# A change to a kernel

A Trainium2 kernel in raw Bass. Each change is traced through the code before it is run; then its result is given, and at the end why.

## The inputs

From the reference program:

~~~python
kernel_name = 'mk_gnn_resnorm_d2_gnn_r8_a79f28'
~~~

The reference program's inputs, by name, type and shape:

~~~text
x: float32 [12500, 64]
src: int32 [200000]
dst: int32 [200000]
edge_attr_16: float32 [200000, 16]
edge_attr_32: float32 [200000, 32]
L0_gnn_W_node: float32 [64, 64]
L0_gnn_W_edge: float32 [16, 4]
L0_gnn_attn_src: float32 [4, 16]
L0_gnn_attn_dst: float32 [4, 16]
L0_gnn_ln_gamma: float32 [64]
L0_gnn_ln_beta: float32 [64]
L1_gnn_W1: float32 [160, 128]
L1_gnn_b1: float32 [128]
L1_gnn_W2: float32 [128, 64]
L1_gnn_b2: float32 [64]
L1_gnn_Wn: float32 [64, 64]
L1_gnn_bn: float32 [64]
~~~

## The kernel

This version passes the check below. Parts that the changes do not touch are left out, as marked.

~~~python
from contextlib import ExitStack
import concourse.bass as bass
from concourse import mybir
F32 = mybir.dt.float32
BF16 = mybir.dt.bfloat16
I32 = mybir.dt.int32
ALU = mybir.AluOpType
ACT = mybir.ActivationFunctionType
AX = mybir.AxisListType
P = 128
N, E = 12500, 200000
D, H, HD = 64, 4, 16
F16, F32E = 16, 32
HID = 128
RECV = HID + D
SLOPE, EPS_SOFTMAX, EPS_LN = 0.2, 1e-8, 1e-5
LANE = 1568
NE = P * LANE
NB = 100
NP = P * NB
NC = 10
QUADS = [(0, 4), (4, 8), (8, NC)]
NPC = NC // 2
NK = NB // NC
REAL_Q = N // NB
ROW = D + 2 * H
ZCOL, MCOL = D, D + H
# ... lines 28 to 32 left out
K1 = LANE // C1
RING1 = 4
BANK = 512
LOW = BANK - 1
HIGH = LANE - LOW
G1E = P // F32E
WEIGHT_DMAS_0, WEIGHT_DMAS_1 = 3, 9
XPARTS = 5
SPREAD = 5
TABS = 4
ZERO_COLS = 2048
NOWHERE = 1 << 20
CUT = 1000.0
def build(nc, x, xT2, src, dst, e16g, e32g, W_node2, W_nodeT2, attn2, W_edge_bd, W1e_bd, W1n, gamma, beta,
          b1, W2, b2, bn, out):
    table0 = nc.dram_tensor("table0", (NP, ROW), F32).ap()
    dst_term = nc.dram_tensor("dst_term", (NE, H), F32).ap()
    rows0 = nc.dram_tensor("rows0", (NE, ROW), F32).ap()
    table1s = nc.dram_tensor("table1s", (NP, HID), F32).ap()
    table1d = nc.dram_tensor("table1d", (NP, HID), F32).ap()
    recv_term = nc.dram_tensor("recv_term", (NE, HID), F32).ap()
    rows1 = nc.dram_tensor("rows1", (NE, HID), F32).ap()
# ... lines 55 to 64 left out
    with ExitStack() as ctx:
        ctx.enter_context(nc.allow_non_contiguous_dma(reason="one column of the small tables: a few elements"))
        def sb(name, shape, dt=F32):
            return ctx.enter_context(nc.sbuf_tensor(name, shape, dt))
        def sem(name):
            return ctx.enter_context(nc.semaphore(name))
        ps = ctx.enter_context(nc.psum_tensor("ps", [P, 8, 512], F32))
        src_idx = sb("src_idx", [P, LANE], I32)
        same = sb("same", [P, LANE])
        node_wide = sb("node_wide", [P, NB * D])
        iota_q = sb("iota_q", [P, NC, P])
        below = sb("below", [P, NC, P])
        carry_sel = sb("carry_sel", [P, NC, P])
# ... lines 78 to 82 left out
        earlier = sb("earlier", [P, P])
# ... lines 84 to 96 left out
        row_bc = sb("row_bc", [P, 3, D])
# ... lines 98 to 104 left out
        has = sb("has", [P, NB])
# ... lines 106 to 109 left out
        ends_i = sb("ends_i", [P, 4], I32)
        ends = sb("ends", [P, 6])
        k10 = sb("k10", [P, NK + 2])
        firsts = sb("firsts", [P, NK + 2])
        nexts = sb("nexts", [P, NK + 2])
        lows = sb("lows", [P, NK + 2])
        eps = sb("eps", [P, 1])
# ... lines 117 to 124 left out
        edge_terms = [sb(f"edge_terms{r}", [P, 4, P]) for r in range(4)]
        def part(arena, at, *shape):
            size = 1
            for s in shape:
                size *= s
            flat = arena[:, at:at + size]
            if len(shape) == 1:
                return flat
            if len(shape) == 2:
                return flat.rearrange("p (a b) -> p a b", b=shape[1])
            return flat.rearrange("p (a b c) -> p a b c", b=shape[1], c=shape[2])
# ... lines 136 to 145 left out
        node_arena = sb("node_arena", [P, 13120])
        dst_i = part(node_arena, 0, LANE).bitcast(I32)
        LW = LANE + 2
# ... lines 149 to 151 left out
        at = 2 * LANE + LW
# ... lines 153 to 160 left out
        RG0 = [part(node_arena, r * NC * ROW, NC, ROW) for r in range(2)]
        xc = [part(node_arena, 1440 + r * NC * D, NC, D) for r in range(2)]
        hc = [part(node_arena, 2720 + r * NC * ROW, NC, ROW) for r in range(2)]
        PSs = [part(node_arena, 4160 + r * NC * HID, NC, HID) for r in range(2)]
        PDs = [part(node_arena, 6720 + r * NC * HID, NC, HID) for r in range(2)]
        ya = part(node_arena, 9280, NC, D)
        x1c = [part(node_arena, (9920, 12456)[r], NC, D) for r in range(2)]
        sq = part(node_arena, 10560, NC, D)
        x1T = [part(node_arena, 11200 + j * P, P) for j in range(2)]
        f8 = part(node_arena, 11456, NC, 2 * H)
        e8 = part(node_arena, 11536, NC, 2 * H)
        cc = part(node_arena, 11736, NC, ROW)
        z1 = part(node_arena, 11616, NC, H)
        z2 = part(node_arena, 11656, NC, H)
        mu = part(node_arena, 11696, NC)
        var = part(node_arena, 11706, NC)
        rstd = part(node_arena, 11716, NC)
        HF = HD + 1
        F0 = [part(node_arena, r * H * HF * T0, H * HF * T0) for r in range(2)]
        F0_h = [f.rearrange("p (h d t) -> p h d t", d=HF, t=T0) for f in F0]
        ps_flat = ps[:, :, :].rearrange("p a b -> p (a b)")
        decay = ps_flat[:, 2 * BANK:2 * BANK + H * HF * T0]
        decay_h = decay.rearrange("p (h d t) -> p h d t", d=HF, t=T0)
        weight = ps[:, 7, 0:H * C0].rearrange("p (h t) -> p h t", t=C0)
# ... lines 185 to 195 left out
        FEATS = BANK // T1
        hold1 = [ps[:, r, 0:FEATS * T1] for r in range(2)]
        hold1_f = [h.rearrange("p (f t) -> p f t", t=T1) for h in hold1]
        PIECES1 = [(f * T1, min(HID, f + FEATS) * T1) for f in range(0, HID, FEATS)]
        RG1 = [part(node_arena, r * NC * HID, NC, HID) for r in range(2)]
        rgT = [part(node_arena, 6560 + j * 4 * P, 4 * P) for j in range(len(QUADS))]
        b2_part = part(node_arena, 0, NB, D)
        fin = [part(node_arena, 2560 + r * NC * D, NC, D) for r in range(2)]
        PAIRS = NB // 2
        weights_in, weights1_in = sem("weights_in"), sem("weights1_in")
# ... lines 206 to 232 left out
        end_ix_ready, rg0_in = sem("end_ix_ready"), [sem("rg0_in0"), sem("rg0_in1")]
        xh_in, node0_used = [sem("xh_in0"), sem("xh_in1")], sem("node0_used")
        sel_ready, carried, x_used = sem("sel_ready"), sem("carried"), sem("carried_used")
        cc_ready, cc_free = sem("cc_ready"), sem("cc_free")
        dvn = sem("dvn")
        e8_ready, f8_ready = sem("e8_ready"), sem("f8_ready")
        own_term, var_ready, std_ready = sem("own_term"), sem("var_ready"), sem("std_ready")
        x1_ready, x1T_mm, x1T_ready, send_mm, recv_mm = sem("x1_ready"), sem("x1T_mm"), sem("x1T_ready"), sem("send_mm"), sem("recv_mm")
        pss_out, pds_out = sem("pss_out"), sem("pds_out")
# ... lines 242 to 256 left out
        sel1_ready, rgT_mm, rgT_ready, agg_mm, agg_used = sem("sel1_ready"), sem("rgT_mm"), sem("rgT_ready"), sem("agg_mm"), sem("agg_used")
        dvf, var1_ready, std1_ready, fin_ready = sem("dvf"), sem("var1_ready"), sem("std1_ready"), sem("fin_ready")
        fin_stored = [sem("fin_stored0"), sem("fin_stored1")]
        block = ctx.enter_context(nc.Block())
        TABG = [min(3, PAIRS - 3 * g) for g in range((PAIRS + 2) // 3)]
        COLS = [(c, min(BANK, LANE + 1 - c)) for c in range(0, LANE + 1, BANK)]
# ... lines 263 to 296 left out
            def chunk0(c, slot, it):
                par = slot % 2
                for z in range(2):
                    sp.dma_start(recv_flat[:, bass.ds(c * (2 * ZERO_COLS) + z * ZERO_COLS, ZERO_COLS)],
                                 zeros[:, :]).then_inc(recv_zeroed, 16)
                sp.wait_ge(edge_mm, c + 1)
                if not (isinstance(c, int) and c + 2 >= K0):
                    sp.dma_start(edge_terms[par][:, :, :], e16g[:, bass.ds(c * 4 + 8, 4), :]).then_inc(e16_in[par], 16)
                sp.wait_ge(rows0_ready, c + 2)
                sp.dma_start(rows0_p[:, bass.ds(c * C0, C0), :], R0[par]).then_inc(rows0_stored[par], 16)
# ... lines 307 to 316 left out
            def tables(k, r):
                sp.wait_ge(pss_out, k * NPC + (NPC + 2))
                sp.dma_start(table1s_q[:, bass.ds(k * NC, NC), :], PSs[r]).then_inc(pss_stored[r], 16)
                sp.wait_ge(pds_out, k * NPC + (NPC + 2))
                sp.dma_start(table1d_q[:, bass.ds(k * NC, NC), :], PDs[r]).then_inc(pds_stored[r], 16)
            def node_rows(k, r):
                sp.wait_ge(node0_used, k + 1)
                sp.dma_start(xc[r], x_q[:, bass.ds(k * NC + 2 * NC, NC), :]).then_inc(xh_in[r], 16)
                sp.dma_start(hc[r], table0_q[:, bass.ds(k * NC + 2 * NC, NC), :]).then_inc(xh_in[r], 16)
# ... lines 326 to 339 left out
            def store1(c, r):
                sp.wait_ge(rows1_ready, c + 2)
                sp.dma_start(rows1_p[:, bass.ds(c * C1, C1), :], H1[r]).then_inc(rows1_stored[r], 16)
            def chunk1(c, s, loads=True, follows=True, stores=True):
                if follows:
                    sp.wait_ge(xf_ready, c + 1)
                    sp.dma_start(X1, recv_p[:, bass.ds(c * C1 + C1, C1), :]).then_inc(recv_in, 16)
                if loads:
                    sp.wait_ge(edge1_mm, c * 2 + 4)
                    sp.dma_start(edge_terms[s][:, :, :], e32g[:, bass.ds(c * 4 + 4 * RING1, 4), :]).then_inc(e32_in[s], 16)
                if stores:
                    store1(c - 1, 1 - s % 2)
# ... lines 352 to 358 left out
            def store_out(k, r):
                sp.wait_ge(fin_ready, k + 1)
                sp.dma_start(out_q[:, bass.ds(k * NC, NC), :], fin[r][0:REAL_Q]).then_inc(fin_stored[r], 16)
# ... lines 362 to 372 left out
        def _(pool):
# ... lines 374 to 387 left out
            pool.iota(iota_q[:, :, :], pattern=[[1, NC], [NB, P]], base=0, channel_multiplier=0,
                      allow_small_or_imprecise_dtypes=True)
            pool.iota(node_id[:, :], pattern=[[1, NB]], base=0, channel_multiplier=NB, allow_small_or_imprecise_dtypes=True)
            pool.iota(k10[:, :], pattern=[[NC, NK + 2]], base=0, channel_multiplier=0, allow_small_or_imprecise_dtypes=True)
            pool.iota(dst_hi[:, 0:1], pattern=[[0, 1]], base=0, channel_multiplier=1,
                      allow_small_or_imprecise_dtypes=True)
            pool.memset(dst_lo[:, 0:1], 0.0).then_inc(consts, 1)
# ... lines 395 to 399 left out
            def gather0(slot):
                for u in range(C0):
                    pool.indirect_dma_start(G0[slot][:, u, :], None, table0,
                                            bass.IndirectOffsetOnAxis(ap=ix[slot][:, u:u + 1], axis=0)).then_inc(gathered0[slot], 16)
# ... lines 404 to 408 left out
            def gather_columns(lo, hi):
                for t in range(lo, hi):
                    slot, u = divmod(t, C0)
                    if u == 0:
                        pool.wait_ge(ix0_ready, slot + 1)
                    pool.indirect_dma_start(G0[slot][:, u, :], None, table0,
                                            bass.IndirectOffsetOnAxis(ap=ix[slot][:, u:u + 1], axis=0)).then_inc(gathered0[slot], 16)
            def scatter_terms(lo, hi):
                for b in range(lo, hi):
                    pool.indirect_dma_start(dst_term, bass.IndirectOffsetOnAxis(ap=start_idx[:, b:b + 1], axis=0),
                                            a_dst[:, b, :], None, bounds_check=NE - 1, oob_is_err=False).then_inc(terms_scattered, 16)
# ... lines 420 to 441 left out
            def gather_last(r, rows, RG, done):
                for b in range(NC):
                    pool.indirect_dma_start(RG[r][:, b, :], None, rows,
                                            bass.IndirectOffsetOnAxis(ap=end_ix[r][:, b:b + 1], axis=0)).then_inc(done[r], 16)
            def scatter_first(r):
                for b in range(NC):
                    pool.indirect_dma_start(recv_term, bass.IndirectOffsetOnAxis(ap=start_ix[r][:, b:b + 1], axis=0),
                                            PDs[r][:, b, :], None, bounds_check=NE - 1, oob_is_err=False).then_inc(pds_scattered[r], 16)
# ... lines 450 to 478 left out
            def gather1(slot):
                for u in range(C1):
                    pool.indirect_dma_start(G1[slot][:, u, :], None, table1s,
                                            bass.IndirectOffsetOnAxis(ap=ix[slot][:, u:u + 1], axis=0)).then_inc(gathered1[slot], 16)
# ... lines 483 to 518 left out
        def _(pe):
            def mm(out_, lhsT, rhs, start=True, stop=True):
                return pe.matmul(out_, lhsT, rhs, start=start, stop=stop)
# ... lines 522 to 550 left out
            def scores(c, par, it2):
                pe.wait_ge(e16_in[par], it2 * 16 + 16)
                pe.wait_ge(edge_mm_free, c + 1)
                for g in range(4):
                    last = mm(ps[:, par, 32 * g:32 * g + 32], edge_terms[par][:, g, :], we_bd[:, :])
                last.then_inc(edge_mm, 1)
# ... lines 557 to 575 left out
            def carry(k):
                pe.wait_ge(sel_ready, k + 1)
                pe.wait_ge(cc_ready, k + 1)
                for b in range(NC):
                    last = mm(ps[:, b // 5, (b % 5) * ROW:(b % 5 + 1) * ROW], carry_sel[:, b, :], carry0[:, :])
                last.then_inc(carried, 1)
            def project(k, r, next_carry):
                def turned(g):
                    pe.transpose(ps[:, 2 + (r + g) % 2, 0:P], x1c[r][:, 2 * g:2 * g + 2, :].rearrange("p a b -> p (a b)"),
                                 ident[:, :]).then_inc(x1T_mm, 1)
                pe.wait_ge(x1_ready, k + 1)
                turned(0)
                for g in range(NPC):
                    turn = (r + g) % 2
                    if g + 1 < NPC:
                        turned(g + 1)
                    pe.wait_ge(x1T_ready, k * NPC + (g + 1))
                    pe.wait_ge(pss_out, k * NPC + (g + 1))
                    for j in range(2):
                        last = mm(ps[:, 4 + turn, j * HID:(j + 1) * HID], x1T[turn], w1n[:, j, 0:HID])
                    last.then_inc(send_mm, 1)
                    pe.wait_ge(pds_out, k * NPC + (g + 1))
                    for j in range(2):
                        o = ps[:, 6 + turn, j * RECV:(j + 1) * RECV]
                        mm(o, x1T[turn], w1n[:, j, HID:HID + RECV], True, False)
                        last = mm(o, ones3[:, :], bias_parts[:, :], False, True)
                    last.then_inc(recv_mm, 1)
                    if g == 2 and next_carry:
                        carry(k + 2)
# ... lines 605 to 632 left out
            for c in range(K1 // RING1 * RING1, K1):
                edge1(c, c % RING1, c // RING1)
            pe.wait_ge(rows1_ready, K1 + 1)
            for h in range(2):
                pe.wait_ge(half_used[h], K1 + 1)
            mm(ps[:, 0, 0:P], H1[(K1 - 1) % 2][:, C1 - 1, :], same_segT[:, :]).then_inc(carry1_mm, 1)
            pe.wait_ge(carry1_cp, 1)
            mm(ps[:, 1, 0:D], rgT[0][:, 0:P], w2[:, :]).then_inc(carry1_mm, 1)
            pe.wait_ge(carry1_cp, 2)
            def node1(k, r, it):
# ... lines 643 to 648 left out
                pe.wait_ge(sel1_ready, k + 1)
                pe.wait_ge(agg_used, k + 1)
                for n, (lo, hi) in enumerate(QUADS):
                    pe.wait_ge(rgT_ready, k * len(QUADS) + (n + 1 + len(QUADS)))
                    for b in range(lo, hi):
                        o = ps[:, 2 * r + b // 5, (b % 5) * D:(b % 5 + 1) * D]
                        mm(o, rgT[n][:, (b - lo) * P:(b - lo + 1) * P], w2[:, :], True, False)
                        last = mm(o, carry_sel[:, b, :], carry1[:, :], False, True)
                last.then_inc(agg_mm, 1)
# ... lines 658 to 661 left out
        def _(act):
            def ix_copy(slot, cols, width, ready):
                act.activation(ix[slot][:, 0:width], src_idx[:, cols], ACT.Copy).then_inc(ready, 1)
            for s in range(2):
                act.sem_inc(row_free[s], 1)
# ... lines 667 to 678 left out
            def hold(c, par):
                act.activation(hold0[par][:, :, 1:T0], same[:, bass.ds(c * C0, C0)].unsqueeze(1).to_broadcast([P, H, C0]),
                               ACT.Copy).then_inc(hold0_ready, 1)
            def turn0(c, slot, copies, holds):
                par = slot % 2
# ... lines 684 to 700 left out
                act.activation(R0[par][:, :, MCOL:ROW].rearrange("p t h -> p h t"), peak[par][:, :, 1:T0],
                               ACT.Copy).then_inc(rows0_ready, 1)
            act.wait_ge(seeds_zero, 1)
            for par in range(2):
# ... lines 705 to 713 left out
            act.activation(big_c, big_b, ACT.Exp).then_inc(carry_exp, 1)
            def root(turn, variance, std):
                act.wait_ge(variance, turn + 1)
                act.activation(rstd, var, ACT.Sqrt, bias=eps[:, 0:1], scale=1.0 / D).then_inc(std, 1)
            def carries_out(k):
                act.wait_ge(carried, k + 1)
                act.wait_ge(cc_free, k + 1)
                act.activation(cc.rearrange("p (a b) c -> p a (b c)", a=2), ps[:, 0:2, 0:5 * ROW], ACT.Copy).then_inc(cc_ready, 1)
            def project(k, r, pairs):
                def transposed(g):
                    turn = (r + g) % 2
                    act.wait_ge(x1T_mm, k * NPC + (g + 1 + NPC))
                    act.activation(x1T[turn], ps[:, 2 + turn, 0:P], ACT.Copy).then_inc(x1T_ready, 1)
                for g in pairs:
                    turn = (r + g) % 2
                    pair = slice(2 * g, 2 * g + 2)
                    if g == 0:
                        transposed(0)
                    if g + 1 < NPC:
                        transposed(g + 1)
                    act.wait_ge(send_mm, k * NPC + (g + 1))
                    act.activation(PSs[r][:, pair, :].rearrange("p b f -> p (b f)"), ps[:, 4 + turn, 0:2 * HID],
                                   ACT.Copy).then_inc(pss_out, 1)
                    bank = ps[:, 6 + turn, 0:2 * RECV].rearrange("p (b f) -> p b f", f=RECV)
                    act.wait_ge(recv_mm, k * NPC + (g + 1))
                    act.activation(PDs[r][:, pair, :], bank[:, :, 0:HID], ACT.Copy)
                    act.activation(node_wide[:, bass.ds(k * (NC * D) + 2 * g * D, 2 * D)].rearrange("p (b f) -> p b f", f=D),
                                   bank[:, :, HID:RECV], ACT.Copy).then_inc(pds_out, 1)
            def slots(k, r, it):
                act.wait_ge(pss_stored[r], it * 16 + 16)
                act.wait_ge(pds_stored[r], it * 16 + 16)
                act.wait_ge(pds_scattered[r], it * (16 * NC) + 16)
                act.reg_add(spare, spare, 1)
                act.activation(start_ix[r][:, :], start_idx[:, bass.ds(k * NC, NC)], ACT.Copy).then_inc(start_ix_ready, 1)
            def turn(k, r, it, last=False):
                act.wait_ge(e8_ready, k + 1)
                act.activation(f8, e8, ACT.Exp).then_inc(f8_ready, 1)
                if r is not None:
                    slots(k - 1, r, it)
                    project(k - 1, r, (0, 1, 2))
                root(k * 2, var_ready, std_ready)
                if not last:
                    carries_out(k + 1)
                if r is not None:
                    project(k - 1, r, (3, 4))
                root(k * 2 + 1, var_ready, std_ready)
# ... lines 760 to 769 left out
            def hold_1(c, r):
                act.activation(hold1_f[r][:, :, 1:T1], same[:, bass.ds(c * C1, C1)].unsqueeze(1).to_broadcast([P, FEATS, C1]),
                               ACT.Copy).then_inc(hold1_ready, 1)
            def recv_1(c, r):
                act.wait_ge(recv_in, c * 16 + 16)
                act.activation(F1_f[XF1[r]][:, :, 1:T1].rearrange("p f t -> p t f"), X1, ACT.Copy).then_inc(xf_ready, 1)
            def rows_1(c, r):
                act.wait_ge(scanned1, c + 2)
                act.wait_ge(rows1_stored[r], (c - r) * 8 + 16)
                act.activation(H1[r], F1_f[HF1[r]][:, :, 1:T1].rearrange("p f t -> p t f"), ACT.Copy).then_inc(rows1_ready, 1)
            def turn1(c, s, copies=True, follows=True, c_later=True):
                r = s % 2
                if follows:
                    act.wait_ge(led_x, c + 1)
                    act.wait_ge(edge1_mm, c * 2 + 2)
                    recv_1(c + 1, 1 - r)
                if c_later:
                    rows_1(c - 1, 1 - r)
                    if follows:
                        hold_1(c + 1, 1 - r)
                for h in range(2):
                    act.wait_ge(half_used[h], c + 2)
                if c_later:
                    act.wait_ge(rows1_ready, c)
                act.activation(F1_f[HF1[r]][:, :, 1:T1].rearrange("p f t -> p t f"), G1[s], ACT.Relu).then_inc(relu_done, 1)
                if copies:
                    ix_copy(s, bass.ds(c * C1 + RING1 * C1, C1), C1, ix1_ready)
# ... lines 797 to 807 left out
            def turned(k, r):
                for n, (lo, hi) in enumerate(QUADS):
                    act.wait_ge(rgT_mm, k * len(QUADS) + (n + 1))
                    act.activation(rgT[n][:, 0:(hi - lo) * P], ps[:, 4 + n, 0:(hi - lo) * P], ACT.Copy).then_inc(rgT_ready, 1)
                act.activation(end_ix[r][:, :], end_idx[:, bass.ds(k * NC + 2 * NC, NC)], ACT.Copy).then_inc(end1_ix_ready, 1)
            act.wait_ge(carry1_cp, 2)
            turned(0, 0)
# ... lines 815 to 822 left out
        def _(dve):
            done = [0]
            def link(ins):
                done[0] += 1
                ins.then_inc(dv, 1)
                dve.wait_ge(dv, done[0])
# ... lines 829 to 833 left out
            dve.sem_inc(cc_free, 1)
            for h in range(2):
                dve.sem_inc(half_used[h], 1)
            dve.sem_inc(agg_used, 2)
            dve.sem_inc(x1T_mm, NPC)
            dve.sem_inc(rgT_ready, len(QUADS))
            dve.memset(end_idx[:, NB:NB + 2 * NC], 0)
            dve.memset(peak[1][:, :, C0:T0], 0.0).then_inc(rows0_ready, 1)
            dve.wait_ge(fused_mm, 1)
            dve.tensor_copy(w0[0:D, D:ROW], ps[0:D, 7, 0:2 * H])
            dve.tensor_copy(w0[D:2 * D, ROW + D:2 * ROW], ps[D:2 * D, 7, 0:2 * H]).then_inc(fused_in, 1)
            for g, m in enumerate(TABG):
                dve.wait_ge(tab_mm, g + 1)
# ... lines 847 to 858 left out
            link(dve.memset(ends[0:1, 4:5], -1.0))
            link(tt(ends[:, 5:6], ends[:, 0:1], ends[:, 1:2], ALU.is_equal))
            link(stt(ends[:, 5:6], ends[:, 5:6], float(4 * NP), ends[:, 0:1], ALU.mult, ALU.add))
            for table, col in ((firsts, 5), (nexts, 1), (lows, 4)):
                ts(table[:, :], k10[:, :], ends[:, col:col + 1], -1.0, ALU.subtract, ALU.mult)
            link(ts(split_i, dst_i, 0xFF, None, ALU.bitwise_and))
            link(dve.tensor_copy(dst_lo[:, 1:LANE + 1], split_i))
            link(ts(split_i, dst_i, 0xFF00, None, ALU.bitwise_and))
            dve.tensor_copy(dst_hi[:, 1:LANE + 1], split_i)
            link(ts(node_half[:, :], node_id[:, :], 0.5, None, ALU.add))
            dve.sem_inc(ends_ready, 1)
            def not_before(k):
                return ts(below[:, :, :], iota_q[:, :, :], lows[:, k], None, ALU.is_ge)
            def lanes_hot(k, r):
                stt(onehot[r], iota_q[:, :, :], nexts[:, k], below[:, :, :], ALU.is_lt, ALU.mult).then_inc(onehot_ready, 1)
            link(not_before(slice(0, 1)))
            lanes_hot(slice(0, 1), 0)
            rows = [ps[:, 4 * i, :] for i in range(2)]
            STEPSC = 6
# ... lines 878 to 880 left out
                    def step(ins):
                        n[0] += 1
                        ins.then_inc(dvc, 1)
                        dve.wait_ge(dvc, it * (2 * STEPSC) + (r * STEPSC + n[0]))
# ... lines 885 to 962 left out
            def wide(ap, shape):
                return ap.to_broadcast(shape)
            STEPS_T = 5
            def turn0(c, slot, it):
# ... lines 967 to 996 left out
                dve.wait_ge(decay_ready, c + 1)
                scan(F0[par], decay, F0[par], 0.0, ALU.mult, ALU.add).then_inc(scanned0, 1)
            with dve.Fori(0, K0 // RING0) as it:
                for slot in range(RING0):
# ... lines 1001 to 1010 left out
            link(dve.tensor_reduce(mc, big_a, AX.X, ALU.max))
            tt(big_b, big_a, wide(mc.unsqueeze(2), [P, H, P]), ALU.subtract).then_inc(carry_exp, 1)
            dve.wait_ge(carry_exp, 2)
            tt(big_c, big_c, seg4, ALU.mult).then_inc(carry_ready, 1)
# ... lines 1015 to 1017 left out
            dve.tensor_copy(carry0[:, 0:MCOL], ps[:, 4, 0:MCOL])
            dve.tensor_copy(carry0[:, MCOL:ROW], mc).then_inc(carry_ready, 1)
            def choose(k, ready):
                ts(carry_sel[:, :, :], iota_q[:, :, :], firsts[:, bass.ds(k, 1)], None, ALU.is_equal).then_inc(ready, 1)
            def norm(chain, turn, variance, std):
                chain(dve.tensor_reduce(mu, ya, AX.X, ALU.add))
                chain(ts(mu, mu, 1.0 / D, None, ALU.mult))
                chain(tt(ya, ya, wide(mu.unsqueeze(2), [P, NC, D]), ALU.subtract))
                chain(tt(sq, ya, ya, ALU.mult))
                dve.tensor_reduce(var, sq, AX.X, ALU.add).then_inc(variance, 1)
                dve.wait_ge(std, turn + 1)
                chain(dve.reciprocal(rstd, rstd))
            def chained(sem_, start, steps):
                n = [0]
                def chain(ins):
                    n[0] += 1
                    ins.then_inc(sem_, 1)
                    dve.wait_ge(sem_, start + n[0])
                def end():
                    assert n[0] == steps, n[0]
                return chain, end
            STEPS0 = 24
            def node0(k, r, it, first=False, more=True):
                chain, end = chained(dvn, k * STEPS0, STEPS0)
                RG, x1 = RG0[r], x1c[r]
                if more:
                    dve.wait_ge(carried, k + 1)
                    choose(k + 1, sel_ready)
                dve.wait_ge(rg0_in[r], it * (16 * NC) + 16 * NC)
                dve.wait_ge(cc_ready, k + 2)
                dve.wait_ge(xh_in[r], it * 32 + 32)
                chain(tt(z1, RG[:, :, MCOL:ROW], cc[:, :, MCOL:ROW], ALU.max))
                tt(e8[:, :, 0:H], RG[:, :, MCOL:ROW], z1, ALU.subtract)
                tt(e8[:, :, H:2 * H], cc[:, :, MCOL:ROW], z1, ALU.subtract).then_inc(e8_ready, 1)
                dve.wait_ge(f8_ready, k + 1)
                tt(z1, RG[:, :, ZCOL:MCOL], f8[:, :, 0:H], ALU.mult)
                chain(tt(z2, cc[:, :, ZCOL:MCOL], f8[:, :, H:2 * H], ALU.mult))
                chain(tt(z1, z1, z2, ALU.add))
                chain(ts(z1, z1, EPS_SOFTMAX, None, ALU.add))
                chain(dve.reciprocal(z1, z1))
                chain(tt(z1, z1, wide(has[:, bass.ds(k * NC, NC)].unsqueeze(2), [P, NC, H]), ALU.mult))
                for i in range(2):
                    last = tt(e8[:, :, H * i:H * i + H], f8[:, :, H * i:H * i + H], z1, ALU.mult)
                chain(last)
                heads = lambda a: a.rearrange("p b (h d) -> p b h d", d=HD)
                tt(heads(ya), heads(RG[:, :, 0:D]), wide(e8[:, :, 0:H].unsqueeze(3), [P, NC, H, HD]), ALU.mult)
                chain(tt(heads(sq), heads(cc[:, :, 0:D]), wide(e8[:, :, H:2 * H].unsqueeze(3), [P, NC, H, HD]), ALU.mult))
                dve.sem_inc(cc_free, 1)
                ts(end_ix[r][:, :], end_idx[:, bass.ds(k * NC + 2 * NC, NC)], 1.0, None, ALU.mult).then_inc(end_ix_ready, 1)
                chain(tt(ya, ya, sq, ALU.add))
                chain(tt(ya, ya, hc[r][:, :, 0:D], ALU.add))
                norm(chain, k * 2, var_ready, std_ready)
                chain(tt(ya, ya, wide(rstd.unsqueeze(2), [P, NC, D]), ALU.mult))
                chain(tt(ya, ya, wide(row_bc[:, 0:1, :], [P, NC, D]), ALU.mult))
                chain(tt(ya, ya, wide(row_bc[:, 1:2, :], [P, NC, D]), ALU.add))
                chain(tt(ya, ya, xc[r], ALU.add))
                dve.sem_inc(node0_used, 1)
                norm(chain, k * 2 + 1, var_ready, std_ready)
                if not first:
                    dve.wait_ge(x1T_mm, k * NPC)
                tt(x1, ya, wide(rstd.unsqueeze(2), [P, NC, D]), ALU.mult).then_inc(x1_ready, 1)
                end()
            choose(0, sel_ready)
            node0(0, 0, 0, first=True)
            with dve.Fori(0, NK // 2 - 1) as it:
                for r in range(2):
                    node0(it * 2 + (r + 1), 1 - r, it + r)
            node0(NK - 1, 1, NK // 2 - 1, more=False)
            dve.wait_ge(pds_out, NB // 2 + 2)
            for r in range(2):
                dve.wait_ge(pss_stored[r], 16 * (NK // 2 + 1))
            own = node_wide[:, :].rearrange("p (b d) -> p b d", d=D)
            link(tt(b2_part, wide(has[:, :].unsqueeze(2), [P, NB, D]), wide(row_bc[:, 2:3, :], [P, NB, D]), ALU.mult))
            link(tt(own, own, b2_part, ALU.add))
            dve.memset(hold1_f[0][:, :, 0:1], 0.0)
            link(dve.memset(hold1_f[1][:, :, 0:1], 0.0))
            dve.sem_inc(rows1_ready, 1)
# ... lines 1095 to 1097 left out
            def scan1(F, hold, done):
                for lo, hi in PIECES1:
                    last = scan(F[:, lo:hi], hold[:, 0:hi - lo], F[:, lo:hi], 0.0, ALU.mult, ALU.add)
                last.then_inc(done, 1)
            def sums1(c, r):
                dve.wait_ge(led_h, c + 1)
                dve.wait_ge(relu_done, c + 1)
                scan1(F1[HF1[r]], hold1[r], scanned1)
            def lead1(c, r):
                dve.wait_ge(scanned1, c + 1)
                dve.tensor_copy(F1_f[HF1[r]][:, :, 0:1], F1_f[HF1[1 - r]][:, :, C1:T1]).then_inc(led_h, 1)
            def turn1(c, s, it, first=False):
                r = s % 2
                if first:
                    dve.tensor_copy(F1_f[XF1[0]][:, :, 0:1], lead.unsqueeze(2)).then_inc(led_x, 1)
                else:
                    dve.wait_ge(scanned_x, c)
                    dve.tensor_copy(F1_f[XF1[r]][:, :, 0:1], F1_f[XF1[1 - r]][:, :, C1:T1]).then_inc(led_x, 1)
                    lead1(c - 1, 1 - r)
                dve.wait_ge(led_x, c + 1)
                dve.wait_ge(xf_ready, c + 1)
                dve.wait_ge(hold1_ready, c + 1)
                if first:
                    dve.memset(F1_f[HF1[1]][:, :, C1:T1], 0.0)
                scan1(F1[XF1[r]], hold1[r], scanned_x)
                if not first:
                    sums1(c - 1, 1 - r)
                dve.wait_ge(gathered1[s], it * (16 * C1) + 16 * C1)
                for h in range(2):
                    pre = G1[s][:, 8 * h:8 * h + 8, :].rearrange("p t f -> p (t f)")
                    dve.wait_ge(edge1_mm, c * 2 + (h + 3))
                    tt(pre, pre, ps[:, 2 + 2 * h:4 + 2 * h, :].rearrange("p a b -> p (a b)"), ALU.add).then_inc(half_used[h], 1)
            turn1(0, 0, 0, first=True)
            with dve.Fori(0, K1 // RING1) as it:
                for i in range(RING1):
                    turn1(it * RING1 + (i + 1), (i + 1) % RING1, it + (i + 1) // RING1)
            turn1(K1 - 1, (K1 - 1) % RING1, (K1 - 1) // RING1)
            lead1(K1 - 1, (K1 - 1) % 2)
            sums1(K1 - 1, (K1 - 1) % 2)
            dve.wait_ge(rg0_in[0], 16 * NB // 2)
            dve.wait_ge(rg0_in[1], 16 * NB // 2)
            dve.tensor_copy(end_ix[0][:, :], end_idx[:, 0:NC])
            link(dve.tensor_copy(end_ix[1][:, :], end_idx[:, NC:2 * NC]))
            dve.sem_inc(end1_ix_ready, 2)
            dve.wait_ge(carry1_mm, 1)
            for r in range(2):
                dve.wait_ge(rows1_stored[r], 16 * (K1 // 2 + 1))
            dve.tensor_copy(rgT[0][:, 0:P], ps[:, 0, 0:P]).then_inc(carry1_cp, 1)
            dve.wait_ge(carry1_mm, 2)
            dve.tensor_copy(carry1[:, :], ps[:, 1, 0:D]).then_inc(carry1_cp, 1)
            STEPS2 = 7
            def node1(k, r, it, more=True):
                chain, end = chained(dvf, k * STEPS2, STEPS2)
                five = lambda a: a.rearrange("p (a b) d -> p a b d", b=5)
                dve.wait_ge(agg_mm, k + 1)
                if more:
                    choose(k + 1, sel1_ready)
                chain(tt(five(ya), ps[:, 2 * r:2 * r + 2, 0:5 * D].rearrange("p a (b d) -> p a b d", d=D),
                         wide(inv_deg[:, bass.ds(k * NC, NC)].rearrange("p (a b) -> p a b", b=5).unsqueeze(3), [P, 2, 5, D]), ALU.mult))
                dve.sem_inc(agg_used, 1)
                chain(tt(ya, ya, node_wide[:, bass.ds(k * (NC * D), NC * D)].rearrange("p (b d) -> p b d", d=D), ALU.add))
                norm(chain, k, var1_ready, std1_ready)
                dve.wait_ge(fin_stored[r], it * 16 + 16)
                tt(fin[r], ya, wide(rstd.unsqueeze(2), [P, NC, D]), ALU.mult).then_inc(fin_ready, 1)
                dve.wait_ge(fin_ready, k + 1)
                end()
            choose(0, sel1_ready)
            with dve.Fori(0, NK // 2 - 1) as it:
                for r in range(2):
                    node1(it * 2 + r, r, it)
            node1(NK - 2, 0, NK // 2 - 1)
            node1(NK - 1, 1, NK // 2 - 1, more=False)
def kernel(**inputs):
# ... lines 1171 to 1176 left out
    def grouped(v, per):
        f = v.shape[1]
        v = lanes(v, 0).reshape(P, LANE // per, per, f)
        return np.ascontiguousarray(v.transpose(2, 3, 1, 0).reshape(per * f, LANE // per, P))
    def placed(shape, blocks):
        m = np.zeros(shape, blocks[0][2].dtype)
        for row, col, v in blocks:
            m[row:row + v.shape[0], col:col + v.shape[1]] = v
        return m
    W1 = a["L1_gnn_W1"]
    arrays = {
# ... lines 1188 to 1194 left out
        "W_nodeT2_d": np.ascontiguousarray(np.tile(a["L0_gnn_W_node"].T, (1, 2))),
# ... lines 1196 to 1205 left out
    args = [nc.dram_tensor(n, v.shape, mybir.dt.from_np(v.dtype), kind="ExternalInput").ap() for n, v in arrays.items()]
    args.append(nc.dram_tensor("out_d", (N, D), F32, kind="ExternalOutput").ap())
# ... lines 1208 to 1210 left out
~~~

## The check

Each version is built for the chip and then run in the instruction-level simulator with its race detector on. The run must end, and the outputs must be finite and agree with the reference within bounds. A version can fail by a data race, a semaphore race, a deadlock, NaN or inf, wrong values, a read of memory that it has not written, or a refusal by the build. The simulator fills memory that was never written with NaN and refuses most reads of bytes that still belong to an earlier tile. The race detector takes semaphore waits and drains, with what follows from them, as order. Queue order serves between TensorE's matmuls and transposes, except in the row-tile case below; on another engine it does not order a compute instruction's write after an earlier compute instruction's read, whatever the distance. It also counts as data races, when nothing orders them, two engines on one PSUM bank and 32-partition quadrant, reads included; two matmuls from different row tiles of one tiling mode into one bank and quadrant; and two Pool instructions in which different Q7 cores both read or both write the same 16 partitions, the cores being counted from each operand's start partition. A wait on an engine's compute instruction covers its earlier compute instructions. Most reads of SBUF or PSUM bytes last written under another tensor's name are refused, padding included.

## Change 1, to the kernel above

~~~diff
--- before.py
+++ after.py
@@ -110,7 +110,8 @@
         ends_i = sb("ends_i", [P, 4], I32)
         ends = sb("ends", [P, 6])
         k10 = sb("k10", [P, NK + 2])
-        firsts = sb("firsts", [P, NK + 2])
+        k1 = sb("k1", [P, NB])
+        first_col = sb("first_col", [P, NB])
         nexts = sb("nexts", [P, NK + 2])
         lows = sb("lows", [P, NK + 2])
         eps = sb("eps", [P, 1])
@@ -163,7 +164,8 @@
         hc = [part(node_arena, 2720 + r * NC * ROW, NC, ROW) for r in range(2)]
         PSs = [part(node_arena, 4160 + r * NC * HID, NC, HID) for r in range(2)]
         PDs = [part(node_arena, 6720 + r * NC * HID, NC, HID) for r in range(2)]
-        ya = part(node_arena, 9280, NC, D)
+        ps_flat = ps[:, :, :].rearrange("p a b -> p (a b)")
+        centred = part(node_arena, 9280, NC, D)
         x1c = [part(node_arena, (9920, 12456)[r], NC, D) for r in range(2)]
         sq = part(node_arena, 10560, NC, D)
         x1T = [part(node_arena, 11200 + j * P, P) for j in range(2)]
@@ -175,10 +177,16 @@
         mu = part(node_arena, 11696, NC)
         var = part(node_arena, 11706, NC)
         rstd = part(node_arena, 11716, NC)
+        X1T_AT = 5 * ROW
+        ya = ps_flat[:, 2 * BANK:2 * BANK + NC * D].rearrange("p (b d) -> p b d", d=D)
+        at = 2 * BANK + NC * D
+        share = ps_flat[:, at:at + NC * 2 * H].rearrange("p (b h) -> p b h", h=2 * H)
+        beta_row = ps_flat[:, at + NC * 2 * H:at + NC * 2 * H + D]
+        q_row = ps[:, 3, BANK - P:BANK]
+        yb = ps_flat[:, 6 * BANK + BANK // 2:6 * BANK + BANK // 2 + NC * D].rearrange("p (b d) -> p b d", d=D)
         HF = HD + 1
         F0 = [part(node_arena, r * H * HF * T0, H * HF * T0) for r in range(2)]
         F0_h = [f.rearrange("p (h d t) -> p h d t", d=HF, t=T0) for f in F0]
-        ps_flat = ps[:, :, :].rearrange("p a b -> p (a b)")
         decay = ps_flat[:, 2 * BANK:2 * BANK + H * HF * T0]
         decay_h = decay.rearrange("p (h d t) -> p h d t", d=HF, t=T0)
         weight = ps[:, 7, 0:H * C0].rearrange("p (h t) -> p h t", t=C0)
@@ -199,7 +207,6 @@
         PIECES1 = [(f * T1, min(HID, f + FEATS) * T1) for f in range(0, HID, FEATS)]
         RG1 = [part(node_arena, r * NC * HID, NC, HID) for r in range(2)]
         rgT = [part(node_arena, 6560 + j * 4 * P, 4 * P) for j in range(len(QUADS))]
-        b2_part = part(node_arena, 0, NB, D)
         fin = [part(node_arena, 2560 + r * NC * D, NC, D) for r in range(2)]
         PAIRS = NB // 2
         weights_in, weights1_in = sem("weights_in"), sem("weights1_in")
@@ -234,7 +241,7 @@
         xh_in, node0_used = [sem("xh_in0"), sem("xh_in1")], sem("node0_used")
         sel_ready, carried, x_used = sem("sel_ready"), sem("carried"), sem("carried_used")
         cc_ready, cc_free = sem("cc_ready"), sem("cc_free")
-        dvn = sem("dvn")
+        dvn, dvh = sem("dvn"), sem("dvh")
         e8_ready, f8_ready = sem("e8_ready"), sem("f8_ready")
         own_term, var_ready, std_ready = sem("own_term"), sem("var_ready"), sem("std_ready")
         x1_ready, x1T_mm, x1T_ready, send_mm, recv_mm = sem("x1_ready"), sem("x1T_mm"), sem("x1T_ready"), sem("send_mm"), sem("recv_mm")
@@ -388,6 +395,7 @@
             pool.iota(iota_q[:, :, :], pattern=[[1, NC], [NB, P]], base=0, channel_multiplier=0,
                       allow_small_or_imprecise_dtypes=True)
             pool.iota(node_id[:, :], pattern=[[1, NB]], base=0, channel_multiplier=NB, allow_small_or_imprecise_dtypes=True)
+            pool.iota(k1[:, :], pattern=[[1, NB]], base=0, channel_multiplier=0, allow_small_or_imprecise_dtypes=True)
             pool.iota(k10[:, :], pattern=[[NC, NK + 2]], base=0, channel_multiplier=0, allow_small_or_imprecise_dtypes=True)
             pool.iota(dst_hi[:, 0:1], pattern=[[0, 1]], base=0, channel_multiplier=1,
                       allow_small_or_imprecise_dtypes=True)
@@ -581,7 +589,7 @@
                 last.then_inc(carried, 1)
             def project(k, r, next_carry):
                 def turned(g):
-                    pe.transpose(ps[:, 2 + (r + g) % 2, 0:P], x1c[r][:, 2 * g:2 * g + 2, :].rearrange("p a b -> p (a b)"),
+                    pe.transpose(ps[:, (r + g) % 2, X1T_AT:X1T_AT + P], x1c[r][:, 2 * g:2 * g + 2, :].rearrange("p a b -> p (a b)"),
                                  ident[:, :]).then_inc(x1T_mm, 1)
                 pe.wait_ge(x1_ready, k + 1)
                 turned(0)
@@ -723,7 +731,7 @@
                 def transposed(g):
                     turn = (r + g) % 2
                     act.wait_ge(x1T_mm, k * NPC + (g + 1 + NPC))
-                    act.activation(x1T[turn], ps[:, 2 + turn, 0:P], ACT.Copy).then_inc(x1T_ready, 1)
+                    act.activation(x1T[turn], ps[:, turn, X1T_AT:X1T_AT + P], ACT.Copy).then_inc(x1T_ready, 1)
                 for g in pairs:
                     turn = (r + g) % 2
                     pair = slice(2 * g, 2 * g + 2)
@@ -859,8 +867,9 @@
             link(dve.memset(ends[0:1, 4:5], -1.0))
             link(tt(ends[:, 5:6], ends[:, 0:1], ends[:, 1:2], ALU.is_equal))
             link(stt(ends[:, 5:6], ends[:, 5:6], float(4 * NP), ends[:, 0:1], ALU.mult, ALU.add))
-            for table, col in ((firsts, 5), (nexts, 1), (lows, 4)):
+            for table, col in ((nexts, 1), (lows, 4)):
                 ts(table[:, :], k10[:, :], ends[:, col:col + 1], -1.0, ALU.subtract, ALU.mult)
+            ts(first_col[:, :], k1[:, :], ends[:, 5:6], -1.0, ALU.subtract, ALU.mult)
             link(ts(split_i, dst_i, 0xFF, None, ALU.bitwise_and))
             link(dve.tensor_copy(dst_lo[:, 1:LANE + 1], split_i))
             link(ts(split_i, dst_i, 0xFF00, None, ALU.bitwise_and))
@@ -1018,13 +1027,17 @@
             dve.tensor_copy(carry0[:, 0:MCOL], ps[:, 4, 0:MCOL])
             dve.tensor_copy(carry0[:, MCOL:ROW], mc).then_inc(carry_ready, 1)
             def choose(k, ready):
-                ts(carry_sel[:, :, :], iota_q[:, :, :], firsts[:, bass.ds(k, 1)], None, ALU.is_equal).then_inc(ready, 1)
-            def norm(chain, turn, variance, std):
-                chain(dve.tensor_reduce(mu, ya, AX.X, ALU.add))
+                tt(carry_sel[:, :, :], wide(q_row.unsqueeze(1), [P, NC, P]),
+                   wide(first_col[:, bass.ds(k * NC, NC)].unsqueeze(2), [P, NC, P]), ALU.is_equal).then_inc(ready, 1)
+            def norm(chain, y, variance, between):
+                chain(dve.tensor_reduce(mu, y, AX.X, ALU.add))
                 chain(ts(mu, mu, 1.0 / D, None, ALU.mult))
-                chain(tt(ya, ya, wide(mu.unsqueeze(2), [P, NC, D]), ALU.subtract))
-                chain(tt(sq, ya, ya, ALU.mult))
+                tt(centred, y, wide(mu.unsqueeze(2), [P, NC, D]), ALU.subtract)
+                chain(tt(y, y, wide(mu.unsqueeze(2), [P, NC, D]), ALU.subtract))
+                chain(tt(sq, y, centred, ALU.mult))
                 dve.tensor_reduce(var, sq, AX.X, ALU.add).then_inc(variance, 1)
+                between()
+            def rooted(chain, turn, std):
                 dve.wait_ge(std, turn + 1)
                 chain(dve.reciprocal(rstd, rstd))
             def chained(sem_, start, steps):
@@ -1036,19 +1049,18 @@
                 def end():
                     assert n[0] == steps, n[0]
                 return chain, end
-            STEPS0 = 24
-            def node0(k, r, it, first=False, more=True):
+            STEPS0 = 22
+            def head(k, r, it):
+                RG = RG0[r]
+                dve.wait_ge(rg0_in[r], it * (16 * NC) + 16 * NC)
+                dve.wait_ge(cc_ready, k + 2)
+                tt(z1, RG[:, :, MCOL:ROW], cc[:, :, MCOL:ROW], ALU.max).then_inc(dvh, 1)
+                dve.wait_ge(dvh, k + 1)
+                tt(e8[:, :, 0:H], RG[:, :, MCOL:ROW], z1, ALU.subtract)
+                tt(e8[:, :, H:2 * H], cc[:, :, MCOL:ROW], z1, ALU.subtract).then_inc(e8_ready, 1)
+            def node0(k, r, it, it_next, first=False, more=2):
                 chain, end = chained(dvn, k * STEPS0, STEPS0)
                 RG, x1 = RG0[r], x1c[r]
-                if more:
-                    dve.wait_ge(carried, k + 1)
-                    choose(k + 1, sel_ready)
-                dve.wait_ge(rg0_in[r], it * (16 * NC) + 16 * NC)
-                dve.wait_ge(cc_ready, k + 2)
-                dve.wait_ge(xh_in[r], it * 32 + 32)
-                chain(tt(z1, RG[:, :, MCOL:ROW], cc[:, :, MCOL:ROW], ALU.max))
-                tt(e8[:, :, 0:H], RG[:, :, MCOL:ROW], z1, ALU.subtract)
-                tt(e8[:, :, H:2 * H], cc[:, :, MCOL:ROW], z1, ALU.subtract).then_inc(e8_ready, 1)
                 dve.wait_ge(f8_ready, k + 1)
                 tt(z1, RG[:, :, ZCOL:MCOL], f8[:, :, 0:H], ALU.mult)
                 chain(tt(z2, cc[:, :, ZCOL:MCOL], f8[:, :, H:2 * H], ALU.mult))
@@ -1057,38 +1069,54 @@
                 chain(dve.reciprocal(z1, z1))
                 chain(tt(z1, z1, wide(has[:, bass.ds(k * NC, NC)].unsqueeze(2), [P, NC, H]), ALU.mult))
                 for i in range(2):
-                    last = tt(e8[:, :, H * i:H * i + H], f8[:, :, H * i:H * i + H], z1, ALU.mult)
+                    last = tt(share[:, :, H * i:H * i + H], f8[:, :, H * i:H * i + H], z1, ALU.mult)
                 chain(last)
                 heads = lambda a: a.rearrange("p b (h d) -> p b h d", d=HD)
-                tt(heads(ya), heads(RG[:, :, 0:D]), wide(e8[:, :, 0:H].unsqueeze(3), [P, NC, H, HD]), ALU.mult)
-                chain(tt(heads(sq), heads(cc[:, :, 0:D]), wide(e8[:, :, H:2 * H].unsqueeze(3), [P, NC, H, HD]), ALU.mult))
+                tt(heads(ya), heads(RG[:, :, 0:D]), wide(share[:, :, 0:H].unsqueeze(3), [P, NC, H, HD]), ALU.mult)
+                chain(tt(heads(sq), heads(cc[:, :, 0:D]), wide(share[:, :, H:2 * H].unsqueeze(3), [P, NC, H, HD]), ALU.mult))
                 dve.sem_inc(cc_free, 1)
                 ts(end_ix[r][:, :], end_idx[:, bass.ds(k * NC + 2 * NC, NC)], 1.0, None, ALU.mult).then_inc(end_ix_ready, 1)
+                dve.wait_ge(xh_in[r], it * 32 + 32)
                 chain(tt(ya, ya, sq, ALU.add))
                 chain(tt(ya, ya, hc[r][:, :, 0:D], ALU.add))
-                norm(chain, k * 2, var_ready, std_ready)
+                def scaled():
+                    tt(centred, xc[r], wide(beta_row.unsqueeze(1), [P, NC, D]), ALU.add).then_inc(node0_used, 1)
+                    chain(tt(ya, ya, wide(row_bc[:, 0:1, :], [P, NC, D]), ALU.mult))
+                norm(chain, ya, var_ready, scaled)
+                rooted(chain, k * 2, std_ready)
                 chain(tt(ya, ya, wide(rstd.unsqueeze(2), [P, NC, D]), ALU.mult))
-                chain(tt(ya, ya, wide(row_bc[:, 0:1, :], [P, NC, D]), ALU.mult))
-                chain(tt(ya, ya, wide(row_bc[:, 1:2, :], [P, NC, D]), ALU.add))
-                chain(tt(ya, ya, xc[r], ALU.add))
-                dve.sem_inc(node0_used, 1)
-                norm(chain, k * 2 + 1, var_ready, std_ready)
+                chain(tt(ya, ya, centred, ALU.add))
+                def next_one():
+                    if more > 1:
+                        dve.wait_ge(carried, k + 2)
+                        choose(k + 2, sel_ready)
+                    if more:
+                        head(k + 1, 1 - r, it_next)
+                norm(chain, ya, var_ready, next_one)
+                rooted(chain, k * 2 + 1, std_ready)
                 if not first:
                     dve.wait_ge(x1T_mm, k * NPC)
                 tt(x1, ya, wide(rstd.unsqueeze(2), [P, NC, D]), ALU.mult).then_inc(x1_ready, 1)
                 end()
+            dve.tensor_copy(beta_row, row_bc[:, 1, :])
+            link(dve.tensor_copy(q_row, iota_q[:, 0, :]))
             choose(0, sel_ready)
-            node0(0, 0, 0, first=True)
-            with dve.Fori(0, NK // 2 - 1) as it:
+            dve.wait_ge(carried, 1)
+            choose(1, sel_ready)
+            head(0, 0, 0)
+            node0(0, 0, 0, 0, first=True)
+            with dve.Fori(0, NK // 2 - 2) as it:
                 for r in range(2):
-                    node0(it * 2 + (r + 1), 1 - r, it + r)
-            node0(NK - 1, 1, NK // 2 - 1, more=False)
+                    node0(it * 2 + (r + 1), 1 - r, it + r, it + 1)
+            node0(NK - 3, 1, NK // 2 - 2, NK // 2 - 1)
+            node0(NK - 2, 0, NK // 2 - 1, NK // 2 - 1, more=1)
+            node0(NK - 1, 1, NK // 2 - 1, 0, more=0)
             dve.wait_ge(pds_out, NB // 2 + 2)
             for r in range(2):
                 dve.wait_ge(pss_stored[r], 16 * (NK // 2 + 1))
-            own = node_wide[:, :].rearrange("p (b d) -> p b d", d=D)
-            link(tt(b2_part, wide(has[:, :].unsqueeze(2), [P, NB, D]), wide(row_bc[:, 2:3, :], [P, NB, D]), ALU.mult))
-            link(tt(own, own, b2_part, ALU.add))
+            def with_b2(col):
+                own = node_wide[:, bass.ds(col * D, D)]
+                stt(own, row_bc[:, 2, :], has[:, bass.ds(col, 1)], own, ALU.mult, ALU.add)
             dve.memset(hold1_f[0][:, :, 0:1], 0.0)
             link(dve.memset(hold1_f[1][:, :, 0:1], 0.0))
             dve.sem_inc(rows1_ready, 1)
@@ -1122,6 +1150,7 @@
                 scan1(F1[XF1[r]], hold1[r], scanned_x)
                 if not first:
                     sums1(c - 1, 1 - r)
+                with_b2(c)
                 dve.wait_ge(gathered1[s], it * (16 * C1) + 16 * C1)
                 for h in range(2):
                     pre = G1[s][:, 8 * h:8 * h + 8, :].rearrange("p t f -> p (t f)")
@@ -1132,6 +1161,8 @@
                 for i in range(RING1):
                     turn1(it * RING1 + (i + 1), (i + 1) % RING1, it + (i + 1) // RING1)
             turn1(K1 - 1, (K1 - 1) % RING1, (K1 - 1) // RING1)
+            for col in range(K1, NB):
+                with_b2(col)
             lead1(K1 - 1, (K1 - 1) % 2)
             sums1(K1 - 1, (K1 - 1) % 2)
             dve.wait_ge(rg0_in[0], 16 * NB // 2)
@@ -1152,15 +1183,17 @@
                 dve.wait_ge(agg_mm, k + 1)
                 if more:
                     choose(k + 1, sel1_ready)
-                chain(tt(five(ya), ps[:, 2 * r:2 * r + 2, 0:5 * D].rearrange("p a (b d) -> p a b d", d=D),
+                chain(tt(five(yb), ps[:, 2 * r:2 * r + 2, 0:5 * D].rearrange("p a (b d) -> p a b d", d=D),
                          wide(inv_deg[:, bass.ds(k * NC, NC)].rearrange("p (a b) -> p a b", b=5).unsqueeze(3), [P, 2, 5, D]), ALU.mult))
                 dve.sem_inc(agg_used, 1)
-                chain(tt(ya, ya, node_wide[:, bass.ds(k * (NC * D), NC * D)].rearrange("p (b d) -> p b d", d=D), ALU.add))
-                norm(chain, k, var1_ready, std1_ready)
+                chain(tt(yb, yb, node_wide[:, bass.ds(k * (NC * D), NC * D)].rearrange("p (b d) -> p b d", d=D), ALU.add))
+                norm(chain, yb, var1_ready, lambda: None)
+                rooted(chain, k, std1_ready)
                 dve.wait_ge(fin_stored[r], it * 16 + 16)
-                tt(fin[r], ya, wide(rstd.unsqueeze(2), [P, NC, D]), ALU.mult).then_inc(fin_ready, 1)
+                tt(fin[r], yb, wide(rstd.unsqueeze(2), [P, NC, D]), ALU.mult).then_inc(fin_ready, 1)
                 dve.wait_ge(fin_ready, k + 1)
                 end()
+            link(dve.tensor_copy(q_row, iota_q[:, 0, :]))
             choose(0, sel1_ready)
             with dve.Fori(0, NK // 2 - 1) as it:
                 for r in range(2):
~~~

### Trace

1. Hunks in order.
   - `firsts` is replaced by `k1` and `first_col`, both [P, 100].
   - `ya` moves from the arena to PSUM, and `centred` takes its arena place.
   - `X1T_AT = 5 * ROW` is added. `share`, `beta_row`, `q_row` and `yb` are new PSUM views.
   - `b2_part` goes, and semaphore `dvh` is new.
   - Pool gains the `k1` iota.
   - PE `turned` and ACT `transposed` move from banks 2 and 3 to banks 0 and 1, column `X1T_AT`.
   - `first_col` is computed. `choose` becomes a tensor_tensor, and `norm` splits off `rooted`.
   - `STEPS0` becomes 22. `head` is pulled out of `node0`, and the node loop is reshaped.
   - `with_b2` runs one column per layer-1 chunk.
   - `node1` uses `yb`, and `q_row` is rewritten before it.

2. PSUM addresses. ROW = 64 + 8 = 72, so X1T_AT = 360 and the transpose ends at 488, inside a bank.
   - `ya` is flat 1024..1664: bank 2 and bank 3 columns 0..128.
   - `share` is 1664..1744 and `beta_row` 1744..1808, which is bank 3 up to column 272.
   - `q_row` is bank 3, 384..512.
   - `yb` is 3328..3968: bank 6 columns 256..512 and bank 7 columns 0..384.
   No bytes overlap among these. `carry` writes columns 0..360 of banks 0 and 1, so its bytes miss the transposes too. The banks, however, are now shared.

3. Operand legality. The Trainium skill's PSUM page allows at most one PSUM tensor input to a VectorE instruction.
   - `choose`: `q_row` in PSUM, `first_col` in SBUF.
   - Heads product: RG in SBUF, `share` in PSUM.
   - `tt(sq, y, centred)`: one PSUM input, which is what `centred` is for.
   - `scaled`: `xc` in SBUF, `beta_row` in PSUM, then `ya` with `row_bc`.
   - `chain(tt(ya, ya, sq))` and `tt(ya, ya, centred)`: one each.
   - `yb` first step: `ps` with `inv_deg`.
   All writes are fp32. Nothing is refused here.

4. Chain counts. `node0`: z2, z1 add, eps, reciprocal, has, share, heads = 7; sq add and hc add = 9; norm adds 4 = 13; `scaled` 14; `rooted` 15; rstd 16; centred 17; norm 21; `rooted` 22. This equals STEPS0. `node1`: 2 + 4 + 1 = 7, equal to STEPS2. The asserts hold.

5. Does the earlier `head` deadlock? In node0(k), `next_one` waits `carried` >= k+2 and `cc_ready` >= k+3.
   - `carried` k+2 comes from carry(k+1), in PE's project(k-1) at g == 2. It needs sel_ready k+2, given by choose(k+1) inside node0(k-1).
   - `cc_ready` k+3 comes from carries_out(k+1), which ACT runs in turn(k) before `root(k * 2 + 1)`, after cc_free k+2 from the middle of node0(k).
   DVE's var_ready for the second root is issued before `next_one`. For k = 0, choose(1) follows `dve.wait_ge(carried, 1)`. At the end, k = 8 has more=1 and k = 9 more=0. No cycle appears in printed lines; PE's opening lines are left out.

6. Does `choose` overwrite `carry_sel` under a matmul? It waits `carried` >= k+2, when carry(k+1) is complete, then writes the selection for k+2. Ordered.

7. `with_b2`: K1 = 98, so c runs 0..97 and the tail adds 98 and 99, each column once. `own` is written once and read much later, behind later DVE waits. `first_col[c] = (c - end) * -1` keeps the old sense: q*100 + b = first becomes q*100 = first - b. Values agree, up to 1100 for the padded layout at most and exact.

8. Now the moved transposes. PE in project(0, 0, ...), with NPC = 5:
   - g=0: turned(0) goes to bank 0 and turned(1) to bank 1. It waits x1T_ready 1.
   - g=1: turned(2) to bank 0, wait x1T_ready 2.
   - g=2: turned(3) to bank 1, wait x1T_ready 3, matmuls, then `carry(2)`, which writes banks 0 and 1.
   - g=3: turned(4) to bank 0, issued before any wait of that trip.
   Among transposes alone, turned(g+1) uses the bank opposite to the copy of g, and the copy of g-1 is covered by the previous x1T_ready wait. That pair closes.

9. Is ACT's copy of transpose 3 ordered against carry(2)? ACT in turn(1) runs project(0, 0, (0, 1, 2)). At g = 2 it calls `transposed(3)`, reading bank 1 columns 360..488, and increments x1T_ready to 4. PE in this project before carry(2) has waited only for x1_ready 1, for x1T_ready 3, for pss_out and pds_out 3 (these start two ahead, so they cover less), for sel_ready 3 and for cc_ready 3. cc_ready 3 is carries_out(1), made in turn 0 before this project. sel_ready 3 is choose(2), made inside node0(0). None follows the copy of transpose 3. So carry's matmuls for b = 5..9 write bank 1 while ACT may be reading bank 1, on all four quadrants.

10. Is `carries_out` ordered against turned(4)? ACT in turn(1) runs `carries_out(2)` after `act.wait_ge(carried, 3)` and reads `ps[:, 0:2, 0:5 * ROW]`. `carried` 3 comes from the last matmul of carry(2). Immediately after it PE issues turned(4) into bank 0, with `x1_ready` already met. PE learns that carries_out(2) is done only from cc_ready 4, awaited in carry(3). ACT does not wait for x1T_mm of transpose 4 before its read either: `transposed(4)` lies in project(0, 0, (3, 4)), after carries_out. Its cc_free wait comes from the middle of node0(1), before which DVE has made no x1T_mm wait. The two are unordered, on one bank and every quadrant.

11. Does disjointness of columns help? The PSUM page states that two engines on one bank and quadrant collide even at disjoint columns, reads included, and the check counts it as a data race. Before the change the transposes sat in banks 2 and 3, away from `carry`. The pattern repeats for every project whose `next_carry` is set.

12. Remaining places. `yb` in bank 6 shares that bank with PE's third-quad transposes and ACT's `ps[:, 4 + n, ...]` copy at n = 2, columns 0..256. ACT's turned(k+1) against DVE's `yb` steps is a further suspicion, but part of node1 is left out and it comes later anyway. `q_row` in bank 3 is read by choose(k+1) after agg_mm k+1, and PE's next aggregation waits sel1_ready, so that holds.

13. Weighing: shapes, operand rules, counts and semaphores hold up, with no deadlock seen. Steps 9 and 10 find PE and ACT unordered on banks 0 and 1 from the first project on, with matmul and transpose close to the ACT reads and no wait between. The forecast is a data race by PSUM bank conflict, ahead of the possible bank 6 one.

Verdict before the run: it fails with a data race (chance of passing: 4 in 100).

### Result

The version failed with a data race.

~~~text
PsumBankConflict: PSUM bank conflict (core 0): PE WRITE(ps) and the earlier Activation READ(ps) both use PSUM bank 1, partitions 0-31, and nothing orders them: the earlier instruction is Activation instruction #514 and engine PE is only synchronized with Activation instructions through #510.
Prior Instruction I-4102 : ACT Activation wait:S[x1T_mm]>=R[Activation_tmp_4099] out=[dt.float32@node_arena_set+11328:[[13120, 128], [1, 128]]] in=[dt.float32@ps_set+872:[[4096, 128], [1, 128]], 0, 1, 0] func=ActivationFunctionType.Copy  update:S[x1T_ready]++1
Current Instruction I-3342 :  PE Matmult out=[dt.float32@ps_set+512:[[4096, 128], [1, 72]]] in=[dt.float32@carry0_set:[[72, 128], [1, 72]], dt.float32@carry_sel_set+640:[[1280, 128], [1, 128]]] start_tensor_calc=True stop_tensor_calc=True tile_size=(128, 128) tile_position=(0, 0) 
~~~

## Trying a fix

Step 9: ACT #514 reads `ps_set+872`, transpose 3; PE's `carry` writes bank 1 at b = 5, synchronized through #510. Transposes need banks without `carry`: 4 and 5, behind the copy of the send two earlier. Likely step 12's `yb` also; `norm` rewrites `y` behind an unawaited read.

~~~diff
--- before.py
+++ after.py
@@ -184,5 +184,5 @@
         beta_row = ps_flat[:, at + NC * 2 * H:at + NC * 2 * H + D]
         q_row = ps[:, 3, BANK - P:BANK]
-        yb = ps_flat[:, 6 * BANK + BANK // 2:6 * BANK + BANK // 2 + NC * D].rearrange("p (b d) -> p b d", d=D)
+        yb = x1c[0]
         HF = HD + 1
         F0 = [part(node_arena, r * H * HF * T0, H * HF * T0) for r in range(2)]
@@ -590,5 +590,6 @@
             def project(k, r, next_carry):
                 def turned(g):
-                    pe.transpose(ps[:, (r + g) % 2, X1T_AT:X1T_AT + P], x1c[r][:, 2 * g:2 * g + 2, :].rearrange("p a b -> p (a b)"),
+                    pe.wait_ge(pss_out, k * NPC + (g + 1))
+                    pe.transpose(ps[:, 4 + (r + g) % 2, X1T_AT:X1T_AT + P], x1c[r][:, 2 * g:2 * g + 2, :].rearrange("p a b -> p (a b)"),
                                  ident[:, :]).then_inc(x1T_mm, 1)
                 pe.wait_ge(x1_ready, k + 1)
@@ -599,5 +600,4 @@
                         turned(g + 1)
                     pe.wait_ge(x1T_ready, k * NPC + (g + 1))
-                    pe.wait_ge(pss_out, k * NPC + (g + 1))
                     for j in range(2):
                         last = mm(ps[:, 4 + turn, j * HID:(j + 1) * HID], x1T[turn], w1n[:, j, 0:HID])
@@ -732,5 +732,5 @@
                     turn = (r + g) % 2
                     act.wait_ge(x1T_mm, k * NPC + (g + 1 + NPC))
-                    act.activation(x1T[turn], ps[:, turn, X1T_AT:X1T_AT + P], ACT.Copy).then_inc(x1T_ready, 1)
+                    act.activation(x1T[turn], ps[:, 4 + turn, X1T_AT:X1T_AT + P], ACT.Copy).then_inc(x1T_ready, 1)
                 for g in pairs:
                     turn = (r + g) % 2
@@ -1033,7 +1033,7 @@
                 chain(dve.tensor_reduce(mu, y, AX.X, ALU.add))
                 chain(ts(mu, mu, 1.0 / D, None, ALU.mult))
-                tt(centred, y, wide(mu.unsqueeze(2), [P, NC, D]), ALU.subtract)
-                chain(tt(y, y, wide(mu.unsqueeze(2), [P, NC, D]), ALU.subtract))
-                chain(tt(sq, y, centred, ALU.mult))
+                chain(tt(centred, y, wide(mu.unsqueeze(2), [P, NC, D]), ALU.subtract))
+                tt(y, y, wide(mu.unsqueeze(2), [P, NC, D]), ALU.subtract)
+                chain(tt(sq, centred, centred, ALU.mult))
                 dve.tensor_reduce(var, sq, AX.X, ALU.add).then_inc(variance, 1)
                 between()
~~~

Banks 0 and 1 return to `carry`. In banks 4 and 5 the sends end at column 256, and the moved `pss_out` wait covers the copy of send g-2 before `turned(g)`; `x1T_ready` covers the copies of transposes. That send needs no later transpose, so no deadlock. `yb` takes `x1c[0]`, dead after layer 0, leaving bank 6 alone. `norm` still chains four steps. The remaining risk is left-out users of banks 2 to 5 or that arena place. Chance of passing: 77 in 100.

The patched version passed the check.

The run bears out step 9's fault: with transposes and sends sharing banks 4 and 5 behind `pss_out`, no conflict is reported; nothing was run on a chip. "Transposes need banks without `carry`" is too strong: waits would also do. The `yb` hunk guessed at left-out lines. It and the `norm` hunk were not tested alone. The patch cures the fault, giving up `yb` in PSUM and some transpose lead.

## Why change 1 failed

The rule comes from the check and the PSUM page: two engines on one bank and quadrant must be ordered, reads included, and disjoint columns do not help. By that page a chip raises `PSUM_COLLISION` and may return wrong reads when they overlap, so the harm is real. Formerly the transposes used banks 2 and 3, which `carry` and `carries_out` never touch.

The trace in hindsight. Step 9 decided it.

Step 7 is false at "up to 1100": `q_row` reaches 127 * 100 = 12700, and `ends` can gain `float(4 * NP)` = 51200. These integers are still exact in fp32, so its conclusion holds.

Step 10's second pair, `carries_out` against transpose 4 in bank 0, follows from the code but is not in the message; the patched version lacks it, since the transposes leave banks 0 and 1. The step is false at "only from cc_ready 4": ACT copies transpose 4 after `carries_out(2)`, so PE's wait for `x1T_ready` 5 at g = 4 covers `carries_out(2)` as well. That wait also comes after turned(4), so the conclusion holds.

Step 12's doubt about `yb` in bank 6 rested on partly left-out `node1` lines. No run settles it; the patched version moves `yb` to `x1c[0]`. Step 5 leaned on PE's unprinted opening; the patched version keeps the earlier `head` and ran to the end, so no deadlock came of it there.

Step 13's "semaphores hold up" passed over `norm`: by the check's rule for engines other than TensorE, `tt(y, y, ...)` is not ordered after the unchained `tt(centred, y, ...)` that reads `y`. The message does not name this pair; the patched version chains that read.

To carry over. When a PSUM tile moves into free columns of a bank that other instructions use, list all PE, ACT and DVE accesses to that bank and find the waits that order each cross-engine pair sharing a 32-partition quadrant. Count which copy a semaphore value really covers when transposes are issued one step ahead.
